# A change to a kernel

A Trainium2 kernel in raw Bass. Each change is traced through the code before it is run; then its result is given, and at the end why.

## The inputs

From the reference program:

~~~python
kernel_name = 'mk_flamingo_gated_d2_seqx_r4_9b6004'
~~~

The reference program's inputs, by name, type and shape:

~~~text
x: float32 [8, 256, 512]
ctx_2048: float32 [8, 256, 512]
g_xattn: float32 [2]
g_ffn: float32 [2]
L0_xattn_q_w: float32 [512, 512]
L0_xattn_q_b: float32 [512]
L0_xattn_k_w: float32 [512, 512]
L0_xattn_k_b: float32 [512]
L0_xattn_v_w: float32 [512, 512]
L0_xattn_v_b: float32 [512]
L0_xattn_k_img_w: float32 [512, 512]
L0_xattn_k_img_b: float32 [512]
L0_xattn_v_img_w: float32 [512, 512]
L0_xattn_v_img_b: float32 [512]
L0_xattn_o_w: float32 [512, 512]
L0_xattn_o_b: float32 [512]
L0_xattn_norm_q_w: float32 [512]
L0_xattn_norm_k_w: float32 [512]
L0_xattn_norm_k_img_w: float32 [512]
L0_ffn_w_gate: float32 [2048, 512]
L0_ffn_w_up: float32 [2048, 512]
L0_ffn_w_down: float32 [512, 2048]
L0_ffn_ln_weight: float32 [2048]
L1_xattn_Wq: float32 [512, 2048]
L1_xattn_Wk: float32 [512, 2048]
L1_xattn_Wv: float32 [512, 2048]
L1_xattn_Wo: float32 [2048, 512]
L1_ffn_ln1_w: float32 [512]
L1_ffn_ln2_w: float32 [512]
L1_ffn_kv_d_w: float32 [512, 128]
L1_ffn_q_d_w: float32 [512, 128]
L1_ffn_k_u_w: float32 [128, 256]
L1_ffn_v_u_w: float32 [128, 512]
L1_ffn_q_u_w: float32 [128, 256]
L1_ffn_rope_k_w: float32 [512, 256]
L1_ffn_rope_q_w: float32 [128, 256]
L1_ffn_o_w: float32 [512, 512]
L1_ffn_sh_gate: float32 [512, 256]
L1_ffn_sh_up: float32 [512, 256]
L1_ffn_sh_down: float32 [256, 512]
L1_ffn_r_gate: float32 [7, 512, 256]
L1_ffn_r_up: float32 [7, 512, 256]
L1_ffn_r_down: float32 [7, 256, 512]
L1_ffn_router_w: float32 [512, 7]
L1_ffn_router_b: float32 [7]
~~~

## The kernel

This version passes the check below. Parts that the changes do not touch are left out, as marked.

~~~python
from contextlib import ExitStack
import numpy as np
import concourse.bass as bass
from concourse import mybir
ALU = mybir.AluOpType
ACT = mybir.ActivationFunctionType
AX = mybir.AxisListType
F32 = mybir.dt.float32
F32R = mybir.dt.float32r
BF16 = mybir.dt.bfloat16
F16 = mybir.dt.float16
I32 = mybir.dt.int32
U32 = mybir.dt.uint32
P = 128
BATCH, SEQ, D = 8, 256, 512
TOK = BATCH * SEQ
TILES = TOK // P
TB = SEQ // P
C = D // P
NH = 16
# ... lines 21 to 36 left out
class Chain:
    def __init__(self, eng, sem, begun):
        self.eng, self.sem, self.begun, self.base, self.n = eng, sem, begun, 0, 0
    def turn(self, base):
        self.base, self.n = base, 0
# ... lines 42 to 44 left out
    def wait(self):
        self.eng.wait_ge(self.sem, self.base + self.n)
# ... lines 47 to 56 left out
class Picks:
    def __init__(self, nc, ctx):
        def sb(name, shape, dt=F32):
            return ctx.enter_context(nc.sbuf_tensor(f"picks_{name}", shape, dt, side="right"))
        self.pick, self.share, self.spread = sb("pick", [P, C, P], F32R), sb("share", [P, 2, D // NH]), sb("spread", [P, 2, P])
PER_WEIGHT = 8
class Handed:
    def __init__(self, nc, ctx, w_dram, banks):
        self.base = nc.sbuf_base
# ... lines 66 to 68 left out
        self.s_ps = banks
        self.w_dram = w_dram
        self.wq_dram = nc.dram_tensor("wq_scratch", (3, P, PER_WEIGHT * 1024), BF16, kind="Internal").ap()
class FirstTiles:
# ... lines 73 to 82 left out
        def sem(name):
            return nc.alloc_semaphore(f"b_{name}")
# ... lines 85 to 89 left out
        def place(name, shape, dt=F32):
# ... lines 91 to 106 left out
        self.base = base
# ... lines 108 to 174 left out
    def silu(self, act, n, k):
# ... lines 176 to 181 left out
        act.activation(self.sg[:, k % 2, :], self.g_ps[:, k % 2, :], ACT.Silu,
                       scale=self.gate_scale[:, n // 2 % 2, n % 2:n % 2 + 1]).then_inc(self.sg_done, 1)
# ... lines 184 to 187 left out
class Attention:
    def __init__(self, nc, ctx, tag, ident, units, s_ps):
        self.ident, self.units = ident[:, :], units
        def sb(name, shape, dt=F32):
            return ctx.enter_context(nc.sbuf_tensor(f"{tag}_{name}", shape, dt))
        self.prob = sb("prob", [P, 2, 4, SEQ])
        self.prob_hi, self.prob_lo = (sb(n, [P, TB, 4, SEQ], F32R) for n in ("prob_hi", "prob_lo"))
        self.neg_peak, self.mass, self.inv_mass = (sb(n, [P, 2, 4]) for n in ("neg_peak", "mass", "inv_mass"))
        self.s_ps = s_ps
        self.t_ps = ctx.enter_context(nc.psum_tensor(f"{tag}_t_ps", [P, TB, 512], F32))
        self.o_ps = ctx.enter_context(nc.psum_tensor(f"{tag}_o_ps", [P, 2, 512], F32))
        def sem(name):
            return nc.alloc_semaphore(f"{tag}_{name}")
        self.s_ready, self.peak_found, self.peak_done, self.exp_done = sem("s_ready"), sem("peak_found"), sem("peak_done"), sem("exp_done")
# ... lines 202 to 204 left out
    def scores(self, pe, b, u, q_of, k_of):
        n = b * self.units + u
        for j in range(4):
# ... lines 208 to 210 left out
            if j % 2 == 1:
                mm.then_inc(self.s_ready, 1)
    def find_peak(self, dve, b, u):
        n = b * self.units + u
        for half in range(2):
            js = slice(2 * half, 2 * half + 2)
            dve.wait_ge(self.s_ready, 2 * n + (half + 1))
            dve.tensor_reduce(self.neg_peak[:, u % 2, js], self.s_ps[:, js, :], AX.X, ALU.max, negate=True).then_inc(self.peak_done, 1)
    def exponentials(self, act, b, u):
        n = b * self.units + u
        act.wait_ge(self.t_ready, at(b, TB * self.units, TB * (u - 1)))
        for j in range(4):
            if j % 2 == 0:
                act.wait_ge(self.peak_done, 2 * n + (j // 2 + 1))
# ... lines 225 to 276 left out
def image_attention(nc, x_res, ident, begun, x_dram, ctx_t, w_t, rows, gate, handed, picks, early, early_gate, early_ln):
    tag = "a"
    HD = D // NH
# ... lines 280 to 284 left out
    PIECE = 1024
# ... lines 286 to 289 left out
    with ExitStack() as ctx:
        def sb(name, shape, dt=F32):
            return ctx.enter_context(nc.sbuf_tensor(f"{tag}_{name}", shape, dt))
        def sem(name):
            return nc.alloc_semaphore(f"{tag}_{name}")
# ... lines 295 to 300 left out
        row = sb("row", [P, 6, D])
# ... lines 302 to 316 left out
        neg_peak = sb("neg_peak", [P, TB, P])
        peak_t = sb("peak_t", [P, SEQ], F32R)
# ... lines 319 to 326 left out
        s_ps = handed.s_ps
# ... lines 328 to 338 left out
        blanked, picked, pick_done, spread_done = sem("blanked"), sem("picked"), sem("pick_done"), sem("spread_done")
# ... lines 340 to 343 left out
        s_ready, peak_done, st_ready, exp_done = sem("s_ready"), sem("peak_done"), sem("st_ready"), sem("exp_done")
# ... lines 345 to 380 left out
        def bank_of(name, s):
            return ring[:, use_of[name, s] % BANKS, :]
        def free_of(name, s):
            return ring_free[use_of[name, s] % BANKS]
        def await_ready(eng, name, s):
            eng.wait_ge(ring_ready, use_of[name, s] + 1)
        def await_free(eng, name, s):
            eng.wait_ge(free_of(name, s), use_of[name, s] // BANKS + 1)
        @block.sync
        def _(sp):
# ... lines 391 to 409 left out
            def load_piece(k):
# ... lines 411 to 416 left out
                cols = slice(n % PER_WEIGHT * PIECE, (n % PER_WEIGHT + 1) * PIECE)
                sp.dma_start(piece(k), handed.w_dram[n // PER_WEIGHT][:, cols]).then_inc(piece_in[r], 16)
            def store_piece(k):
                n = k - PIECES
                cols = slice(n % PER_WEIGHT * PIECE, (n % PER_WEIGHT + 1) * PIECE)
                sp.wait_ge(rounded, n + 1)
                sp.dma_start(handed.wq_dram[n // PER_WEIGHT][:, cols], piece(k).bitcast(BF16)[:, 0:PIECE]).then_inc(piece_out[buffer_of[k]], 16)
# ... lines 424 to 455 left out
        def _(pool):
# ... lines 457 to 473 left out
            pool.memset(neg_peak[:, :, :], 0.0).then_inc(blanked, 1)
            pool.memset(pick_f, 0.0).then_inc(blanked, 1)
            pool.memset(spread_f[:, :, :], 0.0).then_inc(blanked, 1)
            pool.memset(share[:, :, :], 1.0).then_inc(blanked, 1)
            pool.wait_ge(blanked, 4)
            for j in range(4):
                if j > 0:
                    pool.wait_ge(picked, C * j)
                for c in range(C):
                    pool.affine_select(out=pick_f[:, c, :], in_=pick_f[:, c, :], compare_op=ALU.not_equal, fill=1.0,
                                       base=-(HD * j + c), pattern=[[0, P]], channel_multiplier=1).then_inc(picked, 1)
            for r in range(2):
                for j in range(4):
                    mine = slice(HD * j, HD * (j + 1))
                    pool.affine_select(out=spread_f[:, r, mine], in_=spread_f[:, r, mine], compare_op=ALU.not_equal, fill=1.0,
                                       base=-(HD * j + r), pattern=[[0, HD]], channel_multiplier=1)
# ... lines 490 to 514 left out
        def _(pe):
# ... lines 516 to 557 left out
            def turn_peaks(i):
# ... lines 559 to 562 left out
                pe.wait_ge(peak_done, C * i + C)
                use("mt", i, emit)
            def scores(s, c):
# ... lines 566 to 570 left out
                else:
                    pe.wait_ge(peak_done, C * s + c)
                for t in range(TB):
                    tok = slice(t * P, (t + 1) * P)
                    for n, (q, k) in enumerate(((qt_hi, kt_lo), (qt_hi, kt_hi), (qt_lo, kt_hi))):
                        for j in range(4):
                            mine = slice(HD * j, HD * (j + 1))
                            mm = pe.matmul(s_ps[:, j, t, :], q[mine, c, tok], k[mine, c, :], start=n == 0, stop=n == 2)
                mm.then_inc(s_ready, 1)
            def turned_scores(i, c):
                if c == 0:
                    pe.wait_ge(pick_done, 1)
                    await_free(pe, "mt", i)
                else:
                    pe.wait_ge(exp_done, 2 * (C * i + c))
                for t in range(TB):
                    tok = slice(t * P, (t + 1) * P)
                    for n, (k, q) in enumerate(((kt_lo, qt_hi), (kt_hi, qt_hi), (kt_hi, qt_lo))):
                        for j in range(4):
                            mine = slice(HD * j, HD * (j + 1))
                            pe.matmul(s_ps[:, j, t, :], k[mine, c, tok], q[mine, c, :], start=n == 0, stop=False)
                    for j in range(4):
                        mine = slice(HD * j, HD * (j + 1))
# ... lines 594 to 609 left out
            def masses(i, h, r):
# ... lines 611 to 617 left out
                if r == 0:
                    pe.wait_ge(ring_free[use_of[f"m{h}", i] % BANKS], use_of[f"m{h}", i] // BANKS)
                    emit(bank_of(f"m{h}", i)).then_inc(mass_half, 1)
# ... lines 621 to 638 left out
            pe.wait_ge(blanked, 4)
# ... lines 640 to 722 left out
        def _(act):
# ... lines 724 to 730 left out
            def peaks(i):
                await_ready(act, "mt", i)
                if i > 0:
                    act.wait_ge(st_ready, C * i)
                act.activation(peak_t[:, :], bank_of("mt", i)[:, 0:SEQ], ACT.Copy).then_inc(free_of("mt", i), 1)
            def x_high(s, t):
# ... lines 737 to 739 left out
                act.activation(xt_hi[:, :, t * P:(t + 1) * P], chunks(bank_of(f"xt{t}", s)), ACT.Copy).then_inc(xt_hi_done, 1)
            def keys_high(s, t):
                await_ready(act, f"kt{t}", s)
                act.activation(kt_hi[:, :, t * P:(t + 1) * P], chunks(bank_of(f"kt{t}", s)), ACT.Copy).then_inc(kt_hi_done, 1)
            def queries_high(s, t):
                await_ready(act, f"qt{t}", s)
                act.activation(qt_hi[:, :, t * P:(t + 1) * P], chunks(bank_of(f"qt{t}", s)), ACT.Copy).then_inc(qt_hi_done, 1)
# ... lines 747 to 759 left out
            def exponentials(i, c):
# ... lines 761 to 770 left out
                for half in range(2):
                    js = slice(2 * half, 2 * half + 2)
                    act.activation(prob[:, n % 2, js], s_ps[:, js], ACT.Exp).then_inc(exp_done, 1)
# ... lines 774 to 783 left out
            def next_weights(i, place):
                for k in steps_of(i, place):
# ... lines 786 to 791 left out
                    else:
# ... lines 793 to 796 left out
                        act.activation(of, of, ACT.Identity, bias=shifts[:, 0:1], scale=inv_mean[:, w:w + 1]).then_inc(shifted, 1)
# ... lines 798 to 874 left out
        def _(dve):
# ... lines 876 to 925 left out
            def biased(name, s, to, n):
                await_ready(dve, name, s)
                dve.tensor_tensor(to, bank_of(name, s), row[:, n, :], ALU.add).then_inc(free_of(name, s), 1)
# ... lines 929 to 934 left out
            def low(name, s, t, to, high, done):
                dve.wait_ge(done, TB * s + t + 1)
                cols = slice(t * P, (t + 1) * P)
                dve.tensor_tensor(to[:, :, cols], chunks(bank_of(f"{name}{t}", s)), f32(high[:, :, cols]),
                                  ALU.subtract).then_inc(free_of(f"{name}{t}", s), 1)
            def find_peak(s, c):
                dve.wait_ge(s_ready, C * s + c + 1)
                if s > 0:
                    await_ready(dve, "mt", s - 1)
                dve.tensor_reduce(neg_peak[:, :, c::HD].rearrange("p t j -> p j t"), s_ps[:, :, :, :], AX.X, ALU.max,
                                  negate=True).then_inc(peak_done, 1)
            def invert(i, h):
# ... lines 947 to 949 left out
                dve.reciprocal(inv_mass[:, :], bank_of(f"m{h}", i)[:, 0:SEQ]).then_inc(free_of(f"m{h}", i), 1)
            def divide(i, h):
                await_ready(dve, f"n{h}", i)
                dve.wait_ge(o_raw_done, 2 * i + h + 1)
                dve.tensor_tensor(o_f[:, :, :], o_f[:, :, :], bank_of(f"n{h}", i).rearrange("p (r q) -> p r q", r=2),
                                  ALU.mult).then_inc(free_of(f"n{h}", i), 1)
            def add_to_x(i, t):
# ... lines 957 to 959 left out
                dve.scalar_tensor_tensor(x, bank_of(f"o{t}", i), gain[:, 0:1], x, ALU.mult, ALU.add).then_inc(free_of(f"o{t}", i), 1)
# ... lines 961 to 964 left out
            def first_tiles():
                dve.tensor_copy(early.ident_h[:, :], ident[:, :]).then_inc(early.ident_done, 1)
# ... lines 967 to 972 left out
            def mean_magnitudes():
                await_ready(dve, "mean", 0)
                dve.tensor_reduce(total[:, :], bank_of("mean", 0)[:, 0:PIECES].rearrange("p (w k) -> p w k", w=3), AX.X,
                                  ALU.add).then_inc(free_of("mean", 0), 1)
# ... lines 977 to 1065 left out
def quantised_ffn(nc, x_res, ident, begun, handed, early, cross, cross_w, ctx_t):
# ... lines 1067 to 1070 left out
    with ExitStack() as ctx:
        def sb(name, shape, dt=F32):
            return ctx.enter_context(nc.sbuf_tensor(f"b_{name}", shape, dt))
        def sem(name):
            return nc.alloc_semaphore(f"b_{name}")
# ... lines 1076 to 1111 left out
        def _(pool):
            def weight(n, k):
# ... lines 1114 to 1116 left out
                cols = quarter(k)
                pool.tensor_tensor(hw[:, n % 2, cols], h[n % 2][:, cols], lnw[:, cols], ALU.mult).then_inc(hw_done, 1)
# ... lines 1119 to 1177 left out
        def _(act):
# ... lines 1179 to 1183 left out
            def round_h(n):
# ... lines 1185 to 1187 left out
                act.activation(hq[:, :], hw[:, n % 2, :], ACT.Copy, scale=h_scale[:, n % 2:n % 2 + 1], bias=ROUND + HALF_BITS).then_inc(hq_done, 1)
# ... lines 1189 to 1316 left out
class CrossHanded:
    def __init__(self, nc, ctx, base_of_w, banks):
        def sb(name, shape, dt=F32):
            return ctx.enter_context(nc.sbuf_tensor(f"bc_{name}", shape, dt, side="right"))
        def sem(name):
            return nc.alloc_semaphore(f"c_{name}")
# ... lines 1323 to 1326 left out
        self.both = at_offset("ctx", [P, 2, C, SEQ], F32R, self.base_of_context)
# ... lines 1328 to 1331 left out
        self.s_ps = banks[:, 2:4, :, :].rearrange("p b t s -> p (b t) s")
# ... lines 1333 to 1339 left out
        base = self.base = nc.sbuf_top
# ... lines 1341 to 1410 left out
    def heads(self, pe, n, w, hi, lo, k):
        def emit(bank):
            for h in range(2):
                cols = slice((2 * k + h) * P, (2 * k + h + 1) * P)
# ... lines 1415 to 1427 left out
    def inputs_low(self, dve, s, t, of, free):
        tok = slice(t * P, (t + 1) * P)
        dve.wait_ge(self.xt_hi_done, TB * s + t + 1)
        dve.tensor_tensor(self.xt_lo[:, :, tok], chunks(of), f32(self.xt_hi[:, :, tok]), ALU.subtract).then_inc(free, 1)
# ... lines 1432 to 1436 left out
def cross_attention(nc, x_res, ident, begun, handed, kept, ctx_t, w_t, gate, latent_w, latent_ln):
    HD = 2048 // NH
# ... lines 1439 to 1445 left out
    with ExitStack() as ctx:
        def sb(name, shape, dt=F32):
            return ctx.enter_context(nc.sbuf_tensor(f"c_{name}", shape, dt))
        def sem(name):
            return nc.alloc_semaphore(f"c_{name}")
# ... lines 1451 to 1460 left out
        both, ctx_hi, ctx_lo, ctx_f = handed.both, handed.ctx_hi, handed.ctx_lo, handed.ctx_f
# ... lines 1462 to 1503 left out
        def bank_of(name, s):
            return ring[:, use_of[name, s] % 2, :]
        def free_of(name, s):
            return ring_free[use_of[name, s] % 2]
        def await_ready(eng, name, s):
            eng.wait_ge(ring_ready, use_of[name, s] + 1)
        def await_free(eng, name, s):
            eng.wait_ge(free_of(name, s), use_of[name, s] // 2 + 1)
# ... lines 1512 to 1594 left out
        def _(pe):
# ... lines 1596 to 1629 left out
            def turn_x(s, t):
                pe.wait_ge(xn_done, s)
                handed.turn_x(pe, use_of[f"xt{t}", s], t, ident)
# ... lines 1633 to 1638 left out
            def weigh(s):
                await_free(pe, "f4", s)
                await_free(pe, "f5", s)
                att.weigh(pe, s, lambda j, t: (v_hi[:, t, j * HD:(j + 1) * HD], v_lo[:, t, j * HD:(j + 1) * HD]),
# ... lines 1643 to 1648 left out
            def turn_rows(t):
                pe.wait_ge(scaled, 1)
                def emit(bank):
                    for c in range(C):
                        mm = pe.transpose(bank[:, c * P:(c + 1) * P], rows[:, t, c * P:(c + 1) * P], ident[:, :])
# ... lines 1654 to 1702 left out
        def _(act):
# ... lines 1704 to 1710 left out
            def inputs_high(s, t):
# ... lines 1712 to 1715 left out
                handed.inputs_high(act, s, t, bank_of(f"xt{t}", s))
            def front_high(s, k):
                await_ready(act, f"f{k}", s)
                act.activation(front(k)[0], bank_of(f"f{k}", s), ACT.Copy, scale=SCALE if k < 2 else 1.0).then_inc(front_hi_done, 1)
# ... lines 1720 to 1723 left out
            def first_rows():
                act.wait_ge(scales_done, 1)
                act.wait_ge(latent_lo_done, 2)
                for t in range(TB):
                    act.activation(rows[:, t, :], x_res[:, t, :], ACT.Identity, bias=handed.shift[:, t:t + 1],
                                   scale=handed.row_rstd[:, 0, t:t + 1]).then_inc(rows_done, 1)
            def turned_high():
                for t in range(TB):
                    await_ready(act, f"d{t}", LAST)
                    act.activation(xt_hi[:, :, t * P:(t + 1) * P], chunks(bank_of(f"d{t}", LAST)), ACT.Copy).then_inc(turned_hi_done, 1)
# ... lines 1734 to 1737 left out
            for s in TURNS:
# ... lines 1739 to 1769 left out
                if s == LAST:
                    await_ready(act, "dl", LAST)
                    act.activation(handed.lat_hi[:, :, :].rearrange("p n q -> p (n q)"), bank_of("dl", LAST), ACT.Copy).then_inc(lat_hi_done, 1)
# ... lines 1773 to 1787 left out
        def _(dve):
            def front_low(s, k):
                dve.wait_ge(front_hi_done, 6 * s + k + 1)
                high, low = front(k)
                if k < 2:
                    ins = dve.scalar_tensor_tensor(low, bank_of(f"f{k}", s), SCALE, f32(high), ALU.mult, ALU.subtract)
                else:
                    ins = dve.tensor_tensor(low, bank_of(f"f{k}", s), f32(high), ALU.subtract)
                ins.then_inc(free_of(f"f{k}", s), 1)
# ... lines 1797 to 1806 left out
            def turned_low():
                for t in range(TB):
                    cols = slice(t * P, (t + 1) * P)
                    dve.wait_ge(turned_hi_done, t + 1)
                    dve.tensor_tensor(xt_lo[:, :, cols], chunks(bank_of(f"d{t}", LAST)), f32(xt_hi[:, :, cols]),
                                      ALU.subtract).then_inc(free_of(f"d{t}", LAST), 1)
            def add_to_x(s):
                if s == 0:
                    dve.wait_ge(gain_done, 1)
                for t in range(TB):
                    x = x_res[:, s % BATCH * TB + t, :]
                    await_ready(dve, f"o{t}", s)
                    dve.scalar_tensor_tensor(x, bank_of(f"o{t}", s), gain[:, 0:1], x, ALU.mult, ALU.add).then_inc(free_of(f"o{t}", s), 1)
            chain = Chain(dve, chain_steps, begun)
            for s in TURNS:
# ... lines 1822 to 1852 left out
                if turned(s + 2):
                    handed.inputs_low(dve, s + 2, 0, bank_of("xt0", s + 2), free_of("xt0", s + 2))
# ... lines 1855 to 1857 left out
                if s == LAST:
# ... lines 1859 to 1861 left out
                    dve.tensor_tensor(handed.lat_lo[:, :, :].rearrange("p n q -> p (n q)"), bank_of("dl", LAST),
                                      f32(handed.lat_hi[:, :, :]).rearrange("p n q -> p (n q)"), ALU.subtract).then_inc(free_of("dl", LAST), 1)
                if now:
                    att.output_low(dve, s, o_lo[:, :, :], o_hi[:, :, :], att.o_ps[:, :, :].rearrange("p k (j q) -> p (k j) q", j=2))
                if turned(s + 2):
                    handed.inputs_low(dve, s + 2, 1, bank_of("xt1", s + 2), free_of("xt1", s + 2))
# ... lines 1868 to 1884 left out
class ExpertHanded:
    def __init__(self, nc, ctx, late_base, expert_words):
        def sb(name, shape, dt=F32):
            return ctx.enter_context(nc.sbuf_tensor(f"el_{name}", shape, dt))
# ... lines 1889 to 1892 left out
        base = nc.sbuf_base + 4 * TB * D
        self.w_hi = nc.alloc_sbuf_tensor_at("el_w_hi", [P, expert_words], F32R, offset=base)
        self.raw = nc.alloc_sbuf_tensor_at("el_raw", [P, expert_words], F32, offset=base + 4 * expert_words)
# ... lines 1896 to 1908 left out
def latent_attention(nc, x_res, h_res, h_sq, ident, begun, handed, picks, w_dram, rope_dram, late, expert_dram, expert_rows):
    HD = D // NH
    RD = HD // 2
    HALF = NH * RD
    SCALE = float(HD) ** -0.5
# ... lines 1914 to 1921 left out
    with ExitStack() as ctx:
        def sb(name, shape, dt=F32):
            return ctx.enter_context(nc.sbuf_tensor(f"d_{name}", shape, dt))
        def sem(name):
            return nc.alloc_semaphore(f"d_{name}")
        v = sb("v", [P, 2, TB, D])
        a = sb("a", [P, TB, D])
        raw = sb("raw", [P, PART])
        at_f = sb("at_f", [P, C, SEQ])
        kf, qf = sb("kf", [P, TB, NH, HD]), sb("qf", [P, TB, NH, HD])
        first_out = [sb(n, [P, PART], F32R) for n in ("first_out_hi", "first_out_lo")]
# ... lines 1933 to 1939 stand in the diff
        rot = sb("rot", [P, 2, NH, RD])
        qt_hi, qt_lo = sb("qt_hi", [P, C, SEQ], F32R), sb("qt_lo", [P, C, SEQ], F32R)
        kt_hi, kt_lo = sb("kt_hi", [P, C, SEQ], F32R), sb("kt_lo", [P, C, SEQ], F32R)
# ... lines 1943 to 1949 stand in the diff
        ring = ctx.enter_context(nc.psum_tensor("d_ring", [P, BANKS, 512], F32))
        query_places = handed.late_hi, handed.late_lo
        parts = {"rope_k": [w[:, 0:PART] for w in query_places]}
        halves = [[w[:, :].rearrange("p (c n) -> p c n", c=C // 2) for w in first_out],
# ... lines 1954 to 1956 left out
            for name, n in names:
                parts[name] = [w[k][:, at_col:at_col + n] for w in (handed.latent_hi, handed.latent_lo)]
                at_col += n
        for name in ("kv_d", "q_d", "rope_k"):
# ... lines 1961 to 1967 stand in the diff
        products, first_products, q_rotated, k_rotated = sem("products"), sem("first_products"), sem("q_rotated"), sem("k_rotated")
        kt_hi_done, qt_hi_done = sem("kt_hi_done"), sem("qt_hi_done")
        s_ready, peak_done, st_ready, exp_done, cut_done, w_ready = (
            sem(n) for n in ("s_ready", "peak_done", "st_ready", "exp_done", "cut_done", "w_ready"))
# ... lines 1972 to 1974 left out
        UP = 2 * (late.raw.shape[1] // 3)
# ... lines 1976 to 1979 left out
        PLACES = (("lq", 1), ("lk", 1), ("mt", 0), ("q0", 1), ("q1", 1), ("k0", 1), ("k1", 1), ("m0", 0), ("v0", 1),
# ... lines 1981 to 1987 left out
        def bank_of(name, s):
            return ring[:, use_of[name, s] % BANKS, :]
        def free_of(name, s):
            return ring_free[use_of[name, s] % BANKS]
        def await_ready(eng, name, s):
            eng.wait_ge(ring_ready, use_of[name, s] + 1)
        def await_free(eng, name, s):
            eng.wait_ge(free_of(name, s), use_of[name, s] // BANKS + 1)
# ... lines 1996 to 2014 left out
        def _(pool):
# ... lines 2016 to 2042 left out
            def cut(i, c):
                n = C * i + c
                pool.wait_ge(exp_done, 2 * n + 2)
                for t in range(TB):
                    block = prob[:, n % PROBS, :, t * SEQ:t * SEQ + P]
                    ins = pool.affine_select(out=block, in_=block, compare_op=ALU.is_ge, fill=0.0, base=0,
                                             pattern=[[0, 4], [1, P]], channel_multiplier=-1)
                ins.then_inc(cut_done, 1)
            def output_low(i, h):
# ... lines 2052 to 2061 stand in the diff
                now, nxt = here(i), here(i + 1)
                if nxt:
                    rotate("q", i + 1, 0, qf, q_rotated)
                if now:
                    cut(i, 0)
# ... lines 2067 to 2087 left out
        def _(pe):
# ... lines 2089 to 2093 left out
            def turn(name, s, of):
                bank = claim(name, s)
                for c in range(C):
                    mm = pe.transpose(bank[:, c * P:(c + 1) * P], of[:, c * P:(c + 1) * P], ident[:, :])
# ... lines 2098 to 2111 left out
            def from_latents(n, t, w, bank):
                tok = slice(t * P, (t + 1) * P)
                return split_product(pe, bank, (lat_hi[:, n, tok], lat_lo[:, n, tok]), w, True, True)
# ... lines 2115 to 2131 left out
                turn(f"qt{t}", s, heads(qf, t))
            def turn_keys(s, t):
                pe.wait_ge(k_rotated, TB * s + t + 1)
                turn(f"kt{t}", s, heads(kf, t))
            def turn_peaks(i):
# ... lines 2137 to 2143 stand in the diff
                    if s > 0:
                        pe.wait_ge(exp_done, 2 * C * s)
                    for name in ("kt0", "kt1", "qt0", "qt1"):
                        await_free(pe, name, s)
                else:
                    pe.wait_ge(peak_done, C * s + c)
                for t in range(TB):
                    tok = slice(t * P, (t + 1) * P)
                    cols = slice(t * P, t * P + SEQ)
# ... lines 2153 to 2164 stand in the diff
                else:
                    pe.wait_ge(exp_done, 2 * (C * i + c))
                for t in range(TB - 1, -1, -1):
                    tok = slice(t * P, (t + 1) * P)
                    cols = slice(t * P, t * P + SEQ)
                    for n, (k, q) in enumerate(((kt_lo, qt_hi), (kt_hi, qt_hi), (kt_hi, qt_lo))):
                        for j in range(4):
                            mine = slice(HD * j, HD * (j + 1))
                            pe.matmul(s_ps[:, j, cols], k[mine, c, tok], q[mine, c, :], start=n == 0, stop=False)
                    for j in range(4):
                        mine = slice(HD * j, HD * (j + 1))
                        mm = pe.matmul(s_ps[:, j, cols], pick[mine, c, :], peak_t[mine, :], start=False, stop=True)
                mm.then_inc(st_ready, 1)
            def weigh(i, c):
# ... lines 2179 to 2185 left out
                for t in range(TB):
                    for j in range(4):
                        head = slice((4 * c + j) * HD, (4 * c + j + 1) * HD)
                        mm = pe.matmul(o_ps[HD * j:HD * (j + 1), c % 2, t * P:], v[:, (i + 1) % 2, t, head],
                                       prob[:, n % PROBS, j, t * SEQ:SEQ + t * P], start=t == 0, stop=t == TB - 1)
                mm.then_inc(w_ready, 1)
            def masses(i, h):
                bank = claim(f"m{h}", i)
                for r in range(2):
                    n = C * i + 2 * h + r
                    for t in range(TB):
                        for j in range(4):
                            mm = pe.matmul(bank[HD * j:HD * (j + 1), t * P:SEQ], share[:, r, :], prob[:, n % PROBS, j, t * SEQ:SEQ + t * P],
# ... lines 2199 to 2206 left out
            def outputs(i, t, half):
                bank = claim(f"o{t}", i) if half == 0 else bank_of(f"o{t}", i)
# ... lines 2209 to 2215 left out
            pe.wait_ge(blanked, 2)
            for i in TURNS:
# ... lines 2218 to 2252 left out
                if now:
                    weigh(i, 3)
                    masses(i, 1)
                if after and now:
# ... lines 2257 to 2264 stand in the diff
                    turn_inputs(1, 1)
                if now:
                    inverses(i, 1)
                    if i == 0:
# ... lines 2269 to 2287 left out
        def _(act):
# ... lines 2289 to 2291 left out
            def normalise(s):
                if s * TB >= FIRST:
                    act.wait_ge(scales_done, 1)
                for t in range(TB):
                    n = s * TB + t
                    act.activation(h_res[:, n, :], x_res[:, n, :], ACT.Identity, bias=shift[:, n:n + 1],
                                   scale=handed.row_rstd[:, 0, n:n + 1]).then_inc(y_done, 1)
            def inputs(s, t):
# ... lines 2300 to 2302 left out
                act.activation(at_f[:, :, t * P:(t + 1) * P], chunks(bank_of(f"xt{t}", s)), ACT.Copy).then_inc(free_of(f"xt{t}", s), 1)
# ... lines 2304 to 2308 left out
            def latent_high(name, s):
                await_ready(act, name, s)
                await_ready(act, "q1" if name == "lq" else "v1", s - 1)
                act.activation(lat_hi[:, name == "lq", :], bank_of(name, s)[:, 0:SEQ], ACT.Copy).then_inc(lat_hi_done, 1)
            def peaks(i):
# ... lines 2314 to 2320 stand in the diff
                    await_ready(act, f"{name}t{t}", s - 1)
                act.activation(of[:, t].rearrange("p h (k d) -> p k h d", k=2),
                               bank_of(f"{name}{t}", s).rearrange("p (k h d) -> p k h d", k=2, h=NH), ACT.Copy
                               ).then_inc(free_of(f"{name}{t}", s), 1)
            def value(s, t):
# ... lines 2326 to 2328 left out
                act.activation(v[:, (s + 1) % 2, t, :], bank_of(f"v{t}", s), ACT.Copy).then_inc(free_of(f"v{t}", s), 1)
            def turned_high(name, s, t, to, done):
                await_ready(act, f"{name}{t}", s)
                act.activation(to[:, :, t * P:(t + 1) * P], chunks(bank_of(f"{name}{t}", s)), ACT.Copy).then_inc(done, 1)
            def exponentials(i, c):
# ... lines 2334 to 2339 left out
                for half in range(2):
                    js = slice(2 * half, 2 * half + 2)
                    act.activation(prob[:, n % PROBS, js], s_ps[:, js, 0:CAUSAL], ACT.Exp, scale=SCALE).then_inc(exp_done, 1)
# ... lines 2343 to 2358 left out
            def shared_high(k):
                cols = slice(k * UP, UP if k == 0 else None)
# ... lines 2361 to 2363 left out
                act.activation(late.w_hi[:, cols], late.raw[:, cols], ACT.Copy).then_inc(shared_hi_done[k], 1)
# ... lines 2365 to 2428 left out
        def _(dve):
# ... lines 2430 to 2439 left out
            def latent_low(name, s):
                dve.wait_ge(lat_hi_done, 2 * s - (1 if name == "lq" else 0))
                n = name == "lq"
                dve.tensor_tensor(lat_lo[:, n, :], bank_of(name, s)[:, 0:SEQ], f32(lat_hi[:, n, :]), ALU.subtract).then_inc(free_of(name, s), 1)
            def low(name, s, t, to, high, done):
                dve.wait_ge(done, TB * s + t + 1)
                cols = slice(t * P, (t + 1) * P)
# ... lines 2447 to 2457 stand in the diff
                    await_ready(dve, f"n{1 - h}", i - 1 + h)
                dve.reciprocal(inv_mass[:, :], bank_of(f"m{h}", i)[:, 0:SEQ]).then_inc(free_of(f"m{h}", i), 1)
            def divide(i, h):
                await_ready(dve, f"n{h}", i)
                dve.wait_ge(o_raw_done, 2 * i + h + 1)
                dve.tensor_tensor(o_f[:, :, :], o_f[:, :, :], bank_of(f"n{h}", i).rearrange("p (r q) -> p r q", r=2),
                                  ALU.mult).then_inc(free_of(f"n{h}", i), 1)
            def add_to_y(i, t):
                await_ready(dve, f"o{t}", i)
                y = h_res[:, i * TB + t, :]
                dve.tensor_tensor(y, bank_of(f"o{t}", i), y, ALU.add).then_inc(free_of(f"o{t}", i), 1)
# ... lines 2469 to 2480 left out
                dve.tensor_tensor(part[:, 1, :, RD // 2:], x[:, :, 0:RD // 2], sin[:, :, RD // 2:], ALU.mult).then_inc(first_products, 1)
                dve.wait_ge(first_products, t + 1)
                dve.tensor_tensor(x, part[:, 0], part[:, 1], ALU.add).then_inc(k_rotated, 1)
            def shared_low():
# ... lines 2485 to 2492 stand in the diff
            for i in TURNS:
                now, nxt, after = here(i), here(i + 1), here(i + 2)
                if nxt and now:
                    latent_low("lq", i + 1)
# ... lines 2497 to 2544 left out
def expert_ffn(nc, x_res, h_res, h_sq, ident, begun, early, w_dram, out, rows_dram):
    ROUTED = w_dram.shape[0] - 1
    I = w_dram.shape[2] // (3 * C)
    IC = I // P
    W = w_dram.shape[2]
    UP = 2 * C * I
    SLOTS = 8
# ... lines 2552 to 2562 left out
    with ExitStack() as ctx:
        def sb(name, shape, dt=F32):
            return ctx.enter_context(nc.sbuf_tensor(f"e_{name}", shape, dt))
        def at_top(name, shape, dt=F32):
            return ctx.enter_context(nc.sbuf_tensor(f"e_{name}", shape, dt, side="right"))
        def sem(name):
            return nc.alloc_semaphore(f"e_{name}")
        prob, first, second, mask, tot, run_a = (at_top(n, [P, TILES, SLOTS]) for n in ("prob", "first", "second", "mask", "tot", "run_a"))
# ... lines 2571 to 2603 left out
        before, ones, row_no = (raw[:, 1, k * P:(k + 1) * P] for k in range(2, 5))
# ... lines 2605 to 2617 left out
        mask_done, placed, expert_done, halves_done, col_hot, col_valued, valued_done, met_ready, slots_done, shares_valued = (
            sem(n) for n in ("mask_done", "placed", "expert_done", "halves_done", "col_hot", "col_valued", "valued_done", "met_ready",
# ... lines 2620 to 2676 left out
        def _(pool):
# ... lines 2678 to 2680 left out
            pool.affine_select(out=before[:, :], in_=ones[:, :], compare_op=ALU.is_gt, fill=0.0, base=0,
# ... lines 2682 to 2684 left out
            pool.iota(unit_no[:, :], [[1, MOST]], base=0, channel_multiplier=0, allow_small_or_imprecise_dtypes=True)
            pool.iota(row_no[:, :], [[1, P]], base=0, channel_multiplier=0, allow_small_or_imprecise_dtypes=True)
            pool.iota(col_no[:, :], [[1, COLS]], base=0, channel_multiplier=0, allow_small_or_imprecise_dtypes=True)
            pool.iota(pair_no[:, :], [[1, PT]], base=0, channel_multiplier=0, allow_small_or_imprecise_dtypes=True)
            pool.iota(lane[:, :], [[0, 1]], base=1, channel_multiplier=1, allow_small_or_imprecise_dtypes=True)
            pool.iota(blank_row[:, :], [[0, MOST], [P, TB]], base=TOK + 1, channel_multiplier=1,
# ... lines 2691 to 2728 left out
        def _(pe):
            def turn(b):
# ... lines 2731 to 2733 left out
                for t in range(TB):
                    for c in range(C):
                        mm = pe.transpose((t_ps, d_ps)[b % 2][:, t, c * P:(c + 1) * P], r[:, b % 2, t, c * P:(c + 1) * P], ident[:, :])
# ... lines 2737 to 2745 left out
            def turn_back(b):
# ... lines 2747 to 2749 left out
                for t in range(TB):
                    mm = pe.transpose(u_ps[:, b % 2, t * P:(t + 1) * P], prob_t[:, b % 2, t * P:(t + 1) * P], ident[:, :])
                mm.then_inc(pt_ready, 1)
            def find_places():
                pe.wait_ge(mask_done, 1)
                pe.wait_ge(before_done, 1)
                pe.wait_ge(rt_done, TB * BATCH)
                picked = mask[:, :, :].rearrange("p n e -> p (n e)")
# ... lines 2758 to 2768 left out
            def turn_rows(n):
# ... lines 2770 to 2775 left out
                for t in range(TB):
                    for c in range(C):
                        mm = pe.transpose(t_ps[:, t, c * P:(c + 1) * P], gathered(j)[:, t, c * P:(c + 1) * P], ident[:, :])
                mm.then_inc(xt_ready, 1)
            def up(n):
# ... lines 2781 to 2790 left out
                for ps, side, ready in ((g_ps, w[0], g_ready), (u_ps, w[1], u_ready)):
                    for k in range(IC):
                        for c in range(C):
                            cols = slice(k * P, (k + 1) * P)
                            mm = split_product(pe, ps[:, n % 2, k * SEQ:(k + 1) * SEQ], (side[0][:, c, cols], side[1][:, c, cols]),
                                               (hi[:, c, :], lo[:, c, :]), c == 0, c == C - 1)
                    mm.then_inc(ready, 1)
            def down(n):
# ... lines 2799 to 2808 left out
                for t in range(TB):
                    for k in range(IC):
                        tok = slice(t * P, (t + 1) * P)
                        mm = split_product(pe, d_ps[:, t, :], (act_hi[:, n % 2, k, tok], act_lo[:, n % 2, k, tok]),
# ... lines 2813 to 2842 left out
        def _(act):
# ... lines 2844 to 2883 left out
            def take_second(n):
# ... lines 2885 to 2891 left out
                act.activation(r[:, j % 2, 1, :], d_ps[:, 1, :], ACT.Copy, scale=slot_share[:, TB * j + 1:TB * j + 2]).then_inc(d_copied, 1)
# ... lines 2893 to 2903 left out
            for n in range(UNITS):
                middle(n)
                high(n)
                if n == 1:
                    act.wait_ge(col_hot, 1)
                    act.activation(valued[:, :, 1, :], in_col, ACT.Copy, scale=lane[:, 0:1]).then_inc(valued_done, 1)
# ... lines 2910 to 2922 left out
        def _(dve):
# ... lines 2924 to 2944 left out
            def choose():
                dve.wait_ge(prob_in, BATCH)
                dve.wait_ge(numbered, 1)
                for value, hot_one in ((best, first), (next_best, second)):
                    step(dve.tensor_reduce(value[:, :], prob[:, :, :], AX.X, ALU.max))
# ... lines 2950 to 2955 left out
                dve.tensor_tensor(mask[:, :, :], first[:, :, :], second[:, :, :], ALU.add).then_inc(mask_done, 1)
# ... lines 2957 to 3119 left out
def decoder(nc, a, out):
    with ExitStack() as ctx:
        x_res = ctx.enter_context(nc.sbuf_tensor("x_res", [P, TILES, D], F32))
        ident = ctx.enter_context(nc.sbuf_tensor("ident", [P, P], F32))
        begun = ctx.enter_context(nc.semaphore("begun"))
        blank = ctx.enter_context(nc.semaphore("blank"))
        with nc.Block() as block:
            @block.gpsimd
            def _(pool):
                pool.memset(ident[:, :], 0.0).then_inc(blank, 1)
# ... lines 3130 to 3204 left out
~~~

## The check

Each version is built for the chip and then run in the instruction-level simulator with its race detector on. The run must end, and the outputs must be finite and agree with the reference within bounds. A version can fail by a data race, a semaphore race, a deadlock, NaN or inf, wrong values, a read of memory that it has not written, or a refusal by the build. The simulator fills memory that was never written with NaN and refuses most reads of bytes that still belong to an earlier tile.

## Change 1, to the kernel above

~~~diff
--- before.py
+++ after.py
@@ -1933,7 +1933,7 @@
         prob = sb("prob", [P, PROBS, 4, CAUSAL])
         ln, shift, ratio = handed.ln, handed.shift, handed.ratio
         rope = sb("rope_sb", [P, 2, TB, RD])
-        mask_f, mask, ident_b = sb("mask_f", [P, P]), sb("mask", [P, P], BF16), sb("ident_b", [P, P], BF16)
+        mask = sb("mask", [P, SEQ])
         junk = sb("junk", [P, D], BF16)
         at_hi, at_lo = handed.xt_hi, handed.xt_lo
         lat_hi, lat_lo = handed.lat_hi, handed.lat_lo
@@ -1943,7 +1943,7 @@
         o_hi, o_lo = sb("o_hi", [P, C, SEQ], F32R), sb("o_lo", [P, C, SEQ], F32R)
         o_f, inv_mass = sb("o_f", [P, 2, SEQ]), sb("inv_mass", [P, SEQ])
         pick, share, spread_f = picks.pick, picks.share, picks.spread
-        neg_peak = sb("neg_peak", [P, TB, P])
+        peak = sb("peak", [P, TB, P])
         peak_t = sb("peak_t", [P, SEQ], F32R)
         s_ps = ctx.enter_context(nc.psum_tensor("d_s_ps", [P, 4, 512], F32))
         o_ps = ctx.enter_context(nc.psum_tensor("d_o_ps", [P, 2, SEQ], F32))
@@ -1961,7 +1961,7 @@
             parts[name] = [w.rearrange("p (c n) -> p c n", c=C) for w in parts[name]]
         rope_in = sem("rope_in")
         w_in, w_hi_done, w_lo_done = ([sem(f"{n}{k}") for k in range(2)] for n in ("w_in", "w_hi_done", "w_lo_done"))
-        blanked, masked, mask_done = (sem(n) for n in ("blanked", "masked", "mask_done"))
+        blanked, masked = sem("blanked"), sem("masked")
         stats_done, steps, scales_done, y_done, a_done = (sem(n) for n in ("stats_done", "steps", "scales_done", "y_done", "a_done"))
         ring_ready, ring_free = sem("ring_ready"), [sem(f"ring_free{n}") for n in range(BANKS)]
         at_f_done, at_hi_done, at_lo_done, lat_hi_done = (sem(n) for n in ("at_f_done", "at_hi_done", "at_lo_done", "lat_hi_done"))
@@ -2052,10 +2052,10 @@
                 pool.wait_ge(o_hi_done, 2 * i + h + 1)
                 pool.tensor_tensor(o_lo[:, 2 * h:2 * h + 2, :], o_f[:, :, :], f32(o_hi[:, 2 * h:2 * h + 2, :]),
                                    ALU.subtract).then_inc(o_lo_done, 1)
-            pool.memset(mask_f[:, :], 0.0).then_inc(blanked, 1)
-            pool.memset(neg_peak[:, :, :], 0.0).then_inc(blanked, 1)
+            pool.memset(mask[:, :], 0.0).then_inc(blanked, 1)
+            pool.memset(peak[:, :, :], 0.0).then_inc(blanked, 1)
             pool.wait_ge(blanked, 2)
-            pool.affine_select(out=mask_f[:, :], in_=mask_f[:, :], compare_op=ALU.is_ge, fill=-1e30, base=0,
+            pool.affine_select(out=mask[:, P:], in_=mask[:, P:], compare_op=ALU.is_ge, fill=-1e30, base=0,
                                pattern=[[-1, P]], channel_multiplier=1).then_inc(masked, 1)
             pool.wait_ge(rope_in, 16)
             for i in TURNS:
@@ -2137,7 +2137,7 @@
                 pe.wait_ge(peak_done, C * i + C)
                 bank = claim("mt", i)
                 for t in range(TB):
-                    mm = pe.transpose(bank[:, t * P:(t + 1) * P], neg_peak[:, t, :], ident[:, :])
+                    mm = pe.transpose(bank[:, t * P:(t + 1) * P], peak[:, t, :], ident[:, :])
                 mm.then_inc(ring_ready, 1)
             def scores(s, c):
                 if c == 0:
@@ -2153,12 +2153,8 @@
                     for n, (q, k) in enumerate(((qt_hi, kt_lo), (qt_hi, kt_hi), (qt_lo, kt_hi))):
                         for j in range(4):
                             mine = slice(HD * j, HD * (j + 1))
-                            pe.matmul(s_ps[:, j, cols], q[mine, c, tok], k[mine, c, :], start=n == 0, stop=n == 2)
-                for t in range(TB):
-                    for j in range(4):
-                        mm = pe.matmul(s_ps[:, j, 2 * t * P:(2 * t + 1) * P], ident_b[:, :], mask[:, :], start=False, stop=True,
-                                       skip_group_check=True)
-                mm.then_inc(s_ready, 1)
+                            mm = pe.matmul(s_ps[:, j, cols], q[mine, c, tok], k[mine, c, :], start=n == 0, stop=n == 2)
+                    mm.then_inc(s_ready, 1)
             def turned_scores(i, c):
                 if c == 0:
                     await_free(pe, "mt", i)
@@ -2257,8 +2253,6 @@
                     turn_inputs(i + 2, 0)
                     turn_inputs(i + 2, 1)
                 if nxt:
-                    if i == -1:
-                        pe.wait_ge(mask_done, 1)
                     scores(i + 1, 0)
                 if i == -1:
                     turn_inputs(1, 0)
@@ -2314,7 +2308,7 @@
                 await_ready(act, "mt", i)
                 if i > 0:
                     act.wait_ge(st_ready, C * i)
-                act.activation(peak_t[:, :], bank_of("mt", i)[:, 0:SEQ], ACT.Copy).then_inc(free_of("mt", i), 1)
+                act.activation(peak_t[:, :], bank_of("mt", i)[:, 0:SEQ], ACT.Copy, scale=-1.0).then_inc(free_of("mt", i), 1)
             def plain(name, s, t, of):
                 await_ready(act, f"{name}{t}", s)
                 if s > 0:
@@ -2447,11 +2441,15 @@
                 dve.tensor_tensor(to[:, :, cols], chunks(bank_of(f"{name}{t}", s)), f32(high[:, :, cols]),
                                   ALU.subtract).then_inc(free_of(f"{name}{t}", s), 1)
             def find_peak(s, c):
-                dve.wait_ge(s_ready, C * s + c + 1)
                 if s > 0:
                     await_ready(dve, "mt", s - 1)
-                dve.tensor_reduce(neg_peak[:, 0, c::HD], s_ps[:, :, 0:P], AX.X, ALU.max, negate=True)
-                dve.tensor_reduce(neg_peak[:, 1, c::HD], s_ps[:, :, P:P + SEQ], AX.X, ALU.max, negate=True).then_inc(peak_done, 1)
+                for t in range(TB):
+                    dve.wait_ge(s_ready, TB * (C * s + c) + t + 1)
+                    cols = slice(t * P, P + t * SEQ)
+                    for j in range(4):
+                        ins = dve.tensor_tensor_reduce(s_ps[:, j, cols], s_ps[:, j, cols], mask[:, P - t * P:], 1.0, -3e38, ALU.add,
+                                                       ALU.max, peak[:, t, c + j * HD:c + j * HD + 1])
+                ins.then_inc(peak_done, 1)
             def invert(i, h):
                 await_ready(dve, f"m{h}", i)
                 if 2 * i + h > 0:
@@ -2485,8 +2483,6 @@
                 dve.wait_ge(shared_hi_done[0], 1)
                 dve.tensor_tensor(late.w_lo[:, 0:UP], late.raw[:, 0:UP], f32(late.w_hi[:, 0:UP]), ALU.subtract)
             dve.wait_ge(masked, 1)
-            dve.tensor_copy(mask[:, :], mask_f[:, :])
-            dve.tensor_copy(ident_b[:, :], ident[:, :]).then_inc(mask_done, 1)
             dve.wait_ge(rope_in, 16)
             rotate_first(0)
             rotate_first(1)
~~~

### Trace

1. The hunks in order.
- SBUF: `mask_f`, bf16 `mask` and `ident_b` give way to one fp32 `mask` of `[P, SEQ]`.
- `neg_peak` is renamed `peak`, same shape `[P, TB, P]`.
- Semaphore `mask_done` of `latent_attention` is removed.
- Pool: memsets of `mask` and `peak`; `affine_select` now on `mask[:, P:]`.
- PE `turn_peaks` transposes `peak`.
- PE `scores`: the mask matmuls go; `s_ready` is incremented once per `t`.
- PE loop: `pe.wait_ge(mask_done, 1)` goes.
- ACT `peaks`: the Copy gains `scale=-1.0`.
- DVE `find_peak`: a wait per `t` on `s_ready`, and eight in-place `tensor_tensor_reduce` on `s_ps` with accumulator output into `peak`.
- DVE prologue: two `tensor_copy` go; `dve.wait_ge(masked, 1)` stays.

2. Space. Removed per partition: 512 + 256 + 256 = 1024 bytes. Added: 256 × 4 = 1024 bytes. The total is unchanged.

3. Who writes `mask` and `peak` before the first read? `pool.memset(mask[:, :], 0.0)` covers all 256 columns, `pool.memset(peak[:, :, :], 0.0)` all of `peak`, and `pool.wait_ge(blanked, 2)` stands before the select. Apart from the select itself, DVE is the only reader of `mask` and holds at `dve.wait_ge(masked, 1)`, which follows both memsets and the select. PE keeps `pe.wait_ge(blanked, 2)` for the unwritten columns of `peak`. The removed `mask_done` wait guarded `ident_b` and the bf16 `mask`, which PE no longer reads in the printed lines.

4. Shapes and values in `find_peak`, with P = 128, SEQ = 256, HD = 32.
- t = 0: `cols` = 0:128, `mask[:, 128:]` is 128 wide, the triangle. Scores of queries 0..127 against keys 0..127.
- t = 1: `cols` = 128:384, `mask[:, 0:]` is 256 wide: zeros for keys 0..127, triangle for keys 128..255.
Widths agree, and the masked blocks are columns 0:128 and 256:384, the same as the old `2 * t * P:(2 * t + 1) * P`. The output column `c + j * HD` for j = 0..3 equals the old `c::HD`. The sign lost with `negate=True` returns through `scale=-1.0` in `peaks`. The operands are one PSUM tensor input, one SBUF input and an fp32 PSUM output, which fits the rule of at most one PSUM tensor input for VectorE. The builder's signature for `tensor_tensor_reduce` is not printed; the Trainium skill does not say how its arguments are ordered.

5. The count on `s_ready`. PE adds 1 after each `t`, so `scores(s, c)` leaves it at 2(4s + c) + 1 and then 2(4s + c) + 2. DVE waits for `TB * (C * s + c) + t + 1`: (0,0) needs 1 and 2; (0,1) needs 3 and 4; (3,2) needs 29 and 30; (7,3) needs 63 and 64, the total of 8 × 4 × 2. The numbers match. Other waits on this `s_ready` are not among the printed lines. `peak_done` still gets one increment per call, on the last instruction, so `pe.wait_ge(peak_done, C * s + c)` keeps its meaning and no cycle appears.

6. Banks. `s_ps` is `[P, 4, 512]` fp32, so each `j` is 2048 bytes per partition, one whole bank. Both `t` of a head lie in bank `j`: the matmul `cols = slice(t * P, t * P + SEQ)` gives 0:256 for t = 0 and 128:384 for t = 1. The outputs have 128 query rows, so all four quadrants of each bank are written.

7. Does DVE touch a bank while PE writes it? Run `scores(0, 0)`. PE issues 12 matmuls for t = 0; the last carries `mm.then_inc(s_ready, 1)`, value 1. Matmuls complete in program order, as the Trainium skill, "PSUM — Partial Sum Buffer", states, so the increment covers all twelve. PE then goes straight into t = 1: the loop body holds `tok`, `cols` and the matmuls, with no wait. It writes `s_ps[:, j, 128:384]` for j = 0..3, three rounds over the four banks. Meanwhile `dve.wait_ge(s_ready, 1)` has passed, and DVE reads and writes `s_ps[:, j, 0:128]` for j = 0..3. The columns are disjoint, 0:128 against 128:384, but bank and quadrants are the same. The same skill page states that two engines on one bank and quadrant at once collide even at different addresses, and that guards must go by bank, not by address. No semaphore orders DVE's t = 0 instructions after the t = 1 matmuls: the wait for value 2 stands only after the four t = 0 instructions. Nothing orders them before either: PE's wait on `peak_done` sits at the head of `scores`, outside the `t` loop. The old code closed this with a single increment after the last matmul of the call; the change moved that increment inside the loop.

8. Can another wait close the gap? `await_ready(dve, "mt", s - 1)` applies only for s > 0, and it concerns a `ring_ready` increment. For s = 0 it is skipped. Some of the DVE waits ahead of `find_peak(0, 0)` are in the left-out lines 2497 to 2544. At (0,1), PE waits `peak_done >= 1`, issues t = 0, raises `s_ready` to 3, and continues with t = 1 unguarded; the same pattern repeats at (3,2) with 29 and at (7,3) with 63. The unordered pair comes with every call on the printed lines, whatever the timing.

9. Accumulation bits. The t = 1 group opens with `start=n == 0` on each bank, which clears the bits of the bank and overwrites 128:384; columns 0:128 keep their data. DVE's writes leave the bits alone, and `turned_scores` opens each of its groups with `start=n == 0`. The removed matmuls with `skip_group_check=True` were the only ones that leaned on bit state across groups in `scores`. No wrong value arises from this side.

10. DVE's new writes into `s_ps` against later PE writes. The next `scores` waits `peak_done >= C * s + c`. That increment rides on the last of the eight DVE instructions, and the VectorE queue is strict FIFO by the PSUM page. The eight instructions touch disjoint `s_ps` ranges and disjoint `peak` columns, so none reads what its neighbour wrote. The wait that guards `turned_scores` at c = 0 is `await_free(pe, "mt", i)`, behind `turn_peaks`, which waits `peak_done >= C * i + C`. This place closes on those two lines.

11. Weighing. Space, first writes, shapes, signs and counts hold. The legality of the new instruction at build rests on a signature that is not printed, and the printed operands break no stated rule. The fault that the printed lines show is step 7: DVE reads and writes banks 0 to 3 of `s_ps` after `s_ready` reaches 1 while PE's t = 1 matmuls write those banks with no ordering, first in `scores(0, 0)` of `latent_attention`. The forecast is a data race, a PSUM bank conflict between PE and DVE.

Verdict before the run: it fails with a data race (chance of passing: 10 in 100).

### Result

The version failed with a data race.

~~~text
PsumBankConflict: PSUM bank conflict (core 0): DVE READ(d_s_ps) and the earlier PE WRITE(d_s_ps) both use PSUM bank 0, partitions 0-31, and nothing orders them: the earlier instruction is PE instruction #11229 and engine DVE is only synchronized with PE instructions through #11220.
Prior Instruction I-20656 :  PE Matmult out=[dt.float32@d_s_ps_set+128:[[2048, 128], [1, 256]]] in=[dt.float32r@d_kt_hi_set:[[1024, 32], [1, 256]], dt.float32r@d_qt_lo_set+128:[[1024, 32], [1, 128]]] start_tensor_calc=False stop_tensor_calc=True tile_size=(32, 128) tile_position=(0, 0) 
Current Instruction I-24929 : DVE TENSOR_TENSOR_REDUCE_ADD_MAX wait:S[d_s_ready]>=1 out=[dt.float32@d_s_ps_set:[[2048, 128], [1, 128]], dt.float32@d_peak_set:[[256, 128], [1, 1]]] in=[dt.float32@d_s_ps_set:[[2048, 128], [1, 128]], dt.float32@d_mask_set+128:[[256, 128], [1, 128]], -300000000000000000000000000000000000000, 1] isa_opcode=174 verify=True op_name=TENSOR_TENSOR_REDUCE_ADD_MAX rd1_en=True subdim=0 shape=CustomDveShape.TTSS imm2=0.0 row=1 perf_max=0 stateful=False 
~~~

## Trying a fix

Step 7 found this fault. PE #11220 is the last t = 0 matmul, whose increment meets DVE's `d_s_ready` >= 1; PE #11229 is round n = 2, j = 0 of t = 1, still on bank 0. One increment per call, after both `t`, restores the order and the old counts.

~~~diff
--- before.py
+++ after.py
@@ -2155,5 +2155,5 @@
                             mine = slice(HD * j, HD * (j + 1))
                             mm = pe.matmul(s_ps[:, j, cols], q[mine, c, tok], k[mine, c, :], start=n == 0, stop=n == 2)
-                    mm.then_inc(s_ready, 1)
+                mm.then_inc(s_ready, 1)
             def turned_scores(i, c):
                 if c == 0:
@@ -2444,6 +2444,6 @@
                 if s > 0:
                     await_ready(dve, "mt", s - 1)
-                for t in range(TB):
-                    dve.wait_ge(s_ready, TB * (C * s + c) + t + 1)
+                dve.wait_ge(s_ready, C * s + c + 1)
+                for t in range(TB):
                     cols = slice(t * P, P + t * SEQ)
                     for j in range(4):
~~~

The single increment rides on the last matmul of t = 1, so all eight DVE instructions follow every PE write of the call, and PE's wait on `peak_done` holds the next one back. Counts run from 1 to 32 and match `C * s + c + 1`; space is unchanged. What remains is a fault that the first hid, in the in-place reduce's values or its accumulator output. Passing is likely. Chance of passing: 85 in 100.

The patched version passed the check.

The run confirms that one increment after both `t` orders every reduce behind the call's matmuls; the patched version was not run on a chip. The patch cures the fault and gives up the overlap of the t = 0 reduces with the t = 1 matmuls. In the forecast, "PE's wait on `peak_done` holds the next one back" is, for the wait inside `scores`, true for c > 0 only: at c = 0 the printed waits there are `exp_done` (s > 0) and `await_free`.

## Why change 1 failed

The rule comes from the message and from the Trainium skill, "PSUM — Partial Sum Buffer": two engines must not use one bank and quadrant unordered, even at different columns. Before the change, one increment after the last matmul of the call and the wait for `C * s + c + 1` protected these lines. A chip would be harmed when the streams overlap (not run): that page reports a collision error, wrong reads and mostly dropped writes.

The trace in hindsight. Step 7 decided it, on the bank map of step 6. Step 7's "disjoint, 0:128 against 128:384" holds for the t = 1 matmuls. Step 10 is right that `await_free(pe, "mt", i)` guards `turned_scores` at c = 0: the increment comes from ACT's `peaks`, behind `turn_peaks`. Its sentence that the next `scores` waits `peak_done >= C * s + c` holds only for c > 0, since that wait stands in the `else` branch. Step 8 rested partly on left-out DVE lines; the message shows that none of them orders DVE behind the t = 1 matmuls. Step 10 relied on FIFO order for `peak_done`; the patched version keeps those lines, which settles the checker only. The doubt of steps 4 and 11 is settled: `tensor_tensor_reduce` builds, and the patched version keeps it unchanged.

To carry over. When an increment moves inside a matmul loop so that a PSUM reader starts earlier, check which banks the remaining trips write. Disjoint columns of the same bank and quadrant do not make the overlap safe.
